# A change to a kernel

A Trainium2 kernel in raw Bass. Each change is traced through the code before it is run; then its result is given, and at the end why.

## The inputs

From the reference program:

~~~python
kernel_name = 'mk_xattn_ffn_d4_seqx_r8_6072d8'
~~~

The reference program's inputs, by name, type and shape:

~~~text
x: float32 [4, 512, 128]
ctx_1024: float32 [4, 32, 128]
mask_B_ik0: int32 [4]
mask_Bx1xSxS2_bk1: bool [4, 1, 512, 32]
L0_xattn_Wq: float32 [128, 512]
L0_xattn_Wk: float32 [128, 512]
L0_xattn_Wv: float32 [128, 512]
L0_xattn_Wo: float32 [512, 128]
L0_xattn_bo: float32 [128]
L0_ffn_gate_w: float32 [8, 128]
L0_ffn_gate_b: float32 [8]
L0_ffn_expert_bias: float32 [8]
L0_ffn_w1: float32 [8, 128, 512]
L0_ffn_b1: float32 [8, 512]
L0_ffn_w2: float32 [8, 512, 128]
L0_ffn_b2: float32 [8, 128]
L1_xattn_Wq: float32 [128, 128]
L1_xattn_Wk: float32 [128, 128]
L1_xattn_Wv: float32 [128, 128]
L1_xattn_Wo: float32 [128, 128]
L1_ffn_gate: float32 [128, 16]
L1_ffn_W1: float32 [16, 128, 256]
L1_ffn_b1: float32 [16, 256]
L1_ffn_W2: float32 [16, 256, 128]
L1_ffn_b2: float32 [16, 128]
L2_xattn_Wq: float32 [128, 128]
L2_xattn_bq: float32 [128]
L2_xattn_Wk: float32 [128, 128]
L2_xattn_bk: float32 [128]
L2_xattn_Wv: float32 [128, 128]
L2_xattn_bv: float32 [128]
L2_xattn_Wo: float32 [128, 128]
L2_xattn_bo: float32 [128]
L2_ffn_fast_b: float32 [16, 16]
L2_ffn_w_fc: float32 [512, 128]
L2_ffn_w_proj: float32 [128, 512]
L2_ffn_u: float32 [512, 16]
L2_ffn_v: float32 [16, 128]
L2_ffn_gate: float32 []
L3_xattn_Wq: float32 [128, 128]
L3_xattn_Wk: float32 [128, 128]
L3_xattn_Wv: float32 [128, 128]
L3_xattn_Wo: float32 [128, 128]
L3_ffn_signatures_raw: float32 [64, 128]
L3_ffn_knot_values: float32 [8]
L3_ffn_temperature: float32 [1]
L3_ffn_compress_w1: float32 [128, 32]
L3_ffn_compress_b1: float32 [32]
L3_ffn_compress_w2: float32 [32, 2]
L3_ffn_compress_b2: float32 [2]
L3_ffn_spline_w1: float32 [64, 2, 16]
L3_ffn_spline_b1: float32 [64, 16]
L3_ffn_spline_w2: float32 [64, 16, 1]
L3_ffn_spline_b2: float32 [64, 1]
L3_ffn_directions: float32 [64, 128]
L3_ffn_norm_gamma: float32 [128]
L3_ffn_norm_beta: float32 [128]
L3_ffn_output_scale: float32 [1]
~~~

## The kernel

This version passes the check below. Parts that the changes do not touch are left out, as marked.

~~~python
from contextlib import ExitStack
import concourse.bass as bass
from concourse import mybir
F32 = mybir.dt.float32
F32R = mybir.dt.float32r
U8 = mybir.dt.uint8
I32 = mybir.dt.int32
ALU = mybir.AluOpType
ACT = mybir.ActivationFunctionType
AX_X = mybir.AxisListType.X
P = 128
B, S, D = 4, 512, 128
W = S // P
SK = 32
H0, DH0, KW = 8, 64, 8
H, DH = 16, 8
HC = 4
VC = HC * DH + HC
EPS = 1e-5
BIG = 3.0e38
MOE = {1: (8, 4), 3: (16, 2)}
TOPK = {1: 1, 3: 3}
NEG3 = -1.0e9 * DH ** 0.5
KNOTS = 8
CL, TPC = 8, 8
NT = CL * TPC
T = B * W
GT = 4
BODY = 2 * GT
SLOT_TILES = {l: -(-(T * TOPK[l] + MOE[l][0] - 1) // BODY) * BODY for l in MOE}
RING = {l: 8 // MOE[l][1] for l in MOE}
GRID = 16
TAB = 4 * GRID + 1 + D
COMP = 32
def build(nc, A, out):
    ctx = ExitStack()
    with ctx:
        def sb(name, cols, parts=P, dt=F32):
            return ctx.enter_context(nc.sbuf_tensor(name, [parts, cols], dt))
        def sem(name):
            return ctx.enter_context(nc.semaphore(name))
        x = sb("x", B * S)
        bank = [ctx.enter_context(nc.psum_tensor(f"bank{i}", [P, 512], F32)) for i in range(8)]
        xT_ps, s_ps, e_ps, o_ps, y_ps = bank[0], bank[2:4], bank[4:6], [bank[6], bank[1]], bank[7]
        ident = sb("ident", P)
        ones = sb("ones", P)
# ... lines 47 to 56 left out
        xn = sb("xn", S)
        ctxT = sb("ctxT", B * SK)
        peT = sb("peT", SK)
        hcT = sb("hcT", B * SK)
        ctxR = sb("ctxR", B * P)
        b2all = sb("b2all", 16 * P)
# ... lines 63 to 72 left out
        AL = (2, 4, 6)
        wq = {l: sb(f"wq{l}", P) for l in AL}
        wk = {l: sb(f"wk{l}", P) for l in AL}
        wv = {l: sb(f"wv{l}", P) for l in AL}
        wo = {l: sb(f"wo{l}", P) for l in AL}
        bq, bk = sb("bq", 1), sb("bk", 1)
        bv_row = sb("bv_row", P, parts=1)
        kT = sb("kT", B * SK)
        kB = vZ[:, B * 512:2 * B * 512]
        aB = {2: VW0, 4: VW0, 6: sb("aB6", B * 512)}
        vB = {l: sb(f"vB{l}", B * 4 * VC) for l in AL}
        cap4 = sb("cap4", SK)
        cap6 = sb("cap6", B * W * SK)
        mask_u8 = sb("mask_u8", B * W * SK, dt=U8)
        neg3 = sb("neg3", B * W * SK)
        mx = sb("mx", 2 * H)
        e_sb = sb("e_sb", 2 * 512)
        eT = sb("eT", 2 * 512)
        p0, pT0 = e_sb[:, 0:2 * 256], eT[0:64, :]
        rs = sb("rs", 2 * H)
        on = sb("on", S)
        oT = sb("oT", S)
        xnT_all = sb("xnT_all", B * S)
        gw = {l: sb(f"gw{l}", MOE[l][0]) for l in MOE}
        gb = sb("gb", 8)
        eb = sb("eb", 8)
        b1 = {l: sb(f"b1_{l}", MOE[l][0] * MOE[l][1]) for l in MOE}
        r5 = sb("r5", 2 * S)
        lg3 = sb("lg3", T * 16)
        gates = {l: sb(f"gates{l}", T * MOE[l][0]) for l in MOE}
        gv = sb("gv", T * 16)
        ge = sb("ge", T * 16)
        gr = sb("gr", T * 16)
        gsel = sb("gsel", (T + 1) * 16)
        choice = [sb(f"choice{k}", T * 16) for k in range(3)]
        gk = sb("gk", 3 * T)
        gred = sb("gred", T * 2)
        tri = sb("tri", P)
        before = sb("before", 16 * 16)
        full = sb("full", 16)
        number = sb("number", 64, parts=1)
        ntile = sb("ntile", 16)
        first = sb("first", 16)
        ends = sb("ends", 16)
        base = sb("base", 16)
        cmp_ = sb("cmp_", 256)
        slot_at = sb("slot_at", T * 16)
        slot_of = [gv, ge, gr]
        slot_f = sb("slot_f", 3 * T)
        slots = sb("slots", 3 * T, dt=I32)
        esc = A0[0:1, 0:64 * 16]
        es_f = sb("es_f", 64, parts=1)
        es = sb("es", 64, parts=1, dt=I32)
        zero = sb("zero", GT * P)
        wall = sb("wall", 2 * 4096)
        WHALF = 4096
        w1s, w2s = e_sb, eT
        b1s = sb("b1s", 8 * 2)
        b2s = oT
# ... lines 132 to 163 left out
        oneT7 = eT[0:NT, 0:2 * S]
        h7 = e_sb[0:COMP, 0:2 * S]
        comp7 = sb("comp7", T * 2)
        par7 = kB[:, 0:T * (TAB - D)]
# ... lines 168 to 171 left out
        xn7 = vZ[:, 0:B * S]
        s_x = [sem(f"s_x{b}") for b in range(B)]
        s_c0 = sem("s_c0")
        s_ca = sem("s_ca")
        s_cm = sem("s_cm")
        s_c5 = sem("s_c5")
        s_c7 = sem("s_c7")
        s_set = sem("s_set")
        s_hc = sem("s_hc")
        s_pp = sem("s_pp")
        s_pv = sem("s_pv")
        s_pa = sem("s_pa")
        s_var = sem("s_var")
        s_rstd = sem("s_rstd")
        s_xn = sem("s_xn")
        s_xT = sem("s_xT")
        s_xnT = sem("s_xnT")
        s_k = sem("s_k")
        s_kT = sem("s_kT")
        s_v = sem("s_v")
        s_vB = sem("s_vB")
        s_kB = sem("s_kB")
        s_a = sem("s_a")
        s_aB = sem("s_aB")
        s_pw = sem("s_pw")
        s_bo = sem("s_bo")
        s_lg = sem("s_lg")
        s_cap = sem("s_cap")
        s_s = sem("s_s")
        s_sub = sem("s_sub")
        s_exp = sem("s_exp")
        s_e = sem("s_e")
        s_eT = sem("s_eT")
        s_o = sem("s_o")
        s_on = sem("s_on")
        s_oP = sem("s_oP")
        s_oT = sem("s_oT")
        s_y = sem("s_y")
        s_res = sem("s_res")
        s_s0, s_sub0, s_exp0, s_p0, s_pP0, s_pT0 = (sem(n) for n in (
            "s_s0", "s_sub0", "s_exp0", "s_p0", "s_pP0", "s_pT0"))
        s_g = sem("s_g")
        s_gsub = sem("s_gsub")
        s_gexp = sem("s_gexp")
        s_gate = sem("s_gate")
        s_rank = sem("s_rank")
        s_sel = sem("s_sel")
        s_slot = sem("s_slot")
        s_zero = sem("s_zero")
        s_wall = sem("s_wall")
        s_b2l = sem("s_b2l")
        s_sc_x = sem("s_sc_x")
        s_xs = [sem(f"s_xs{r}") for r in range(2)]
        s_xt = sem("s_xt")
        s_xc = sem("s_xc")
# ... lines 227 to 242 left out
        def tile_of(buf, i, n=P):
            return buf[:, i * n:(i + 1) * n]
        def one_bank(b):
            return bank[(0, 1, 6, 7)[b]]
        def table_bank(w):
            return bank[(2, 3, 4, 5, 0, 1, 6, 7)[w // 2]]
        def batch_of(b):
            return x[:, bass.ds(b * S, S)]
        res_before = {0: 0, 2: 4, 4: 8, 5: 12, 6: 16}
        att_before = {2: 0, 4: 4, 6: 8}
        moe_before = {1: 0, 3: 4}
        tile_before = {1: 0, 3: SLOT_TILES[1]}
        gather_before = {1: 0, 3: 16 * T * TOPK[1]}
        landed = {1: 16 * W * TOPK[1], 3: 16 * W * (TOPK[1] + TOPK[3])}
        def norm_no(l, b):
            return {(5, 0): 19, (4, 3): 20}.get((l, b), 4 * l + b)
        NSL = max(SLOT_TILES.values())
        xbuf = nc.dram_tensor("xbuf", (NSL * P, D), F32, kind="Internal").ap()
        ybuf = nc.dram_tensor("ybuf", (NSL * P, D), F32, kind="Internal").ap()
        def groups(buf):
            return buf.rearrange("(g w p) f -> p g w f", w=GT, p=P)
        loads = {}
        block = ctx.enter_context(nc.Block())
        @block.sync
        def _(sp):
            def load(s, dst, src):
                sp.dma_start(dst, src).then_inc(s, 16)
                loads[s.name] = loads.get(s.name, 0) + 16
            def rows(src, n=P):
                return src.partition_broadcast(n)
            load(s_c0, ctxT[:, :], A["ctxT"])
            load(s_c0, peT[:, :], A["peT"])
# ... lines 275 to 329 left out
            def group_load(l, g, r):
                sp.dma_start(xs[:, r * GT * P:(r + 1) * GT * P].rearrange("p (w f) -> p w f", w=GT),
                             groups(xbuf)[:, bass.ds(g, 1)].rearrange("p g w f -> p (g w) f")).then_inc(s_xs[r], 16)
            def group_store(l, g, r):
                sp.dma_start(groups(ybuf)[:, bass.ds(g, 1)].rearrange("p g w f -> p (g w) f"),
                             ys[:, r * GT * P:(r + 1) * GT * P].rearrange("p (w f) -> p w f", w=GT)).then_inc(s_ys[r], 16)
            for l in MOE:
                E, C = MOE[l]
# ... lines 338 to 342 left out
                else:
                    sp.wait_ge(s_gad, 4)
                    load(s_wall, wall[:, 0:E * C * P].rearrange("p (e f) -> p e f", e=E), A[f"w1_{l}"].rearrange("e p f -> p e f"))
                    load(s_wall, wall[:, WHALF:WHALF + E * C * P].rearrange("p (e f) -> p e f", e=E), A[f"w2_{l}"].rearrange("e p f -> p e f"))
                load(s_b2l, b2all[:, 0:E * P], rows(A["L0_ffn_b2" if l == 1 else "L1_ffn_b2"].rearrange("e f -> (e f)")))
                sp.wait_ge(s_sc_x, gather_before[l] + 16 * T * TOPK[l])
                for r in range(2):
# ... lines 350 to 363 left out
            sp.wait_ge(s_out, 16 * B)
        @block.gpsimd
        def _(pool):
            nc.gpsimd.memset(mhalf[:, :], -0.5).then_inc(s_set, 1)
            nc.gpsimd.memset(onerow[:, :], 1.0).then_inc(s_set, 1)
            nc.gpsimd.memset(ones[:, :], 1.0).then_inc(s_res, 1)
            nc.gpsimd.memset(vZ[:, :], 0.0).then_inc(s_set, 1)
            nc.gpsimd.memset(neg3[:, :], NEG3).then_inc(s_set, 1)
            nc.gpsimd.memset(cap6[:, :], BIG).then_inc(s_set, 1)
            nc.gpsimd.memset(zero[:, :], 0.0).then_inc(s_set, 1)
            nc.gpsimd.memset(gsel[:, :], 0.0).then_inc(s_set, 1)
            pool.wait_ge(s_set, 7)
            pool.wait_ge(s_res, 1)
            def power(n):
                pool.wait_ge(s_var, n + 1)
                if n:
                    pool.wait_ge(s_xn, n)
                nc.gpsimd.tensor_scalar(nmr[:, :], mv[:, 0:2 * W:2], -1.0, None, ALU.mult)
                nc.gpsimd.tensor_tensor(rstd[:, :], veps[:, :], mhalf[:, :], ALU.pow).then_inc(s_pw, 1)
                pool.wait_ge(s_pw, n + 1)
                nc.gpsimd.tensor_tensor(nmr[:, :], nmr[:, :], rstd[:, :], ALU.mult).then_inc(s_rstd, 1)
            def scatter(l):
                pool.wait_ge(s_slot, 1 if l == 1 else 2)
                pool.wait_ge(s_zero, loads["s_zero"])
                for k in range(TOPK[l]):
                    for t in range(T):
                        c = k * T + t
                        nc.gpsimd.indirect_dma_start(xbuf[0:SLOT_TILES[l] * P], bass.IndirectOffsetOnAxis(slots[:, c:c + 1], 0), tile_of(xn_all, t), None).then_inc(s_sc_x, 16)
            def gather(l, b, part):
                K = TOPK[l]
                for t in (b * W + 2 * part, b * W + 2 * part + 1):
                    for k in range(K):
                        c = k * T + t
                        nc.gpsimd.indirect_dma_start(tile_of(yg, t * K + k), None, ybuf[0:SLOT_TILES[l] * P], bass.IndirectOffsetOnAxis(slots[:, c:c + 1], 0)).then_inc(s_gat[b], 16)
            def add_bo(b):
                pool.wait_ge(s_xn, norm_no(4, b) + 1)
                nc.gpsimd.tensor_tensor(tile_of(x, b, S).rearrange("p (w f) -> p w f", w=W),
                                        tile_of(x, b, S).rearrange("p (w f) -> p w f", w=W),
                                        bo4[:, :].unsqueeze(1).to_broadcast([P, W, D]), ALU.add).then_inc(s_bo, 1)
            for n in range(2 * B):
                power(n)
            for l in MOE:
                scatter(l)
                for r in range(2):
                    pool.wait_ge(s_ys[r], 16 * (tile_before[l] + SLOT_TILES[l]) // BODY)
                gather(l, 0, 0)
                gather(l, 0, 1)
                for b in range(1, B):
                    gather(l, b, 0)
                    power(4 * l + 3 + b)
                    gather(l, b, 1)
                    if l == 3:
                        add_bo(b - 1)
                if l == 1:
                    for n in range(11, 16):
                        power(n)
                else:
                    power(norm_no(5, 0))
                    power(norm_no(4, 3))
                    add_bo(B - 1)
                    for n in range(21, 24):
                        power(n)
            for n in range(24, 32):
                power(n)
            pool.wait_ge(s_c7, loads["s_c7"])
            for b in range(B):
                pool.wait_ge(s_res, 21)
                nc.gpsimd.tensor_tensor(tile_of(xb7, b, S).rearrange("p (w f) -> p w f", w=W),
                                        tile_of(x, b, S).rearrange("p (w f) -> p w f", w=W),
                                        beta[:, :].unsqueeze(1).to_broadcast([P, W, D]), ALU.add).then_inc(s_xb, 1)
            for b in range(B):
                pool.wait_ge(s_var, 32 + b + 1)
                nc.gpsimd.tensor_tensor(rstd[:, :], veps[:, :], mhalf[:, :], ALU.pow).then_inc(s_rstd, 1)
        @block.vector
        def _(dve):
            v = nc.vector
            def bn(n, src):
                for w in range(W):
                    v.bn_stats(stats[:, w * 6:w * 6 + 6], src(w))
                dve.drain()
                if n:
                    dve.wait_ge(s_rstd, n)
                for w in range(W):
                    v.bn_aggr(mv[:, 2 * w:2 * w + 2], stats[:, w * 6:w * 6 + 6])
                dve.drain()
                v.tensor_scalar_add(veps[:, :], mv[:, 1:2 * W:2], EPS).then_inc(s_var, 1)
            def stats_of(n, b):
                dve.drain()
                bn(n, lambda w: tile_of(x, b * W + w))
            def normed(n, b, dst=None):
                dve.wait_ge(s_rstd, n + 1)
                if n:
                    dve.wait_ge(s_xT, n)
                for w in range(W):
                    i = v.tensor_scalar(tile_of(xn if dst is None else dst, w), tile_of(x, b * W + w), mv[:, 2 * w:2 * w + 1],
                                        rstd[:, w:w + 1], ALU.subtract, ALU.mult)
                i.then_inc(s_xn, 1)
            def norm(n, b, dst=None):
                stats_of(n, b)
                normed(n, b, dst)
            def add_y(layer, b):
                k = res_before[layer]
                dve.wait_ge(s_y, b + (k + 1))
                if layer == 4:
                    dve.wait_ge(s_bo, b + 1)
                y = o_ps[b % 2] if layer == 5 else y_ps
                v.tensor_tensor(tile_of(x, b, S), tile_of(x, b, S), y[:, :], ALU.add).then_inc(s_res, 1)
            dve.wait_ge(s_x[0], 16)
            norm(0, 0)
            dve.wait_ge(s_c0, loads["s_c0"])
            v.tensor_tensor(hcT[:, :].rearrange("p (b j) -> p b j", b=B), ctxT[:, :].rearrange("p (b j) -> p b j", b=B),
                            peT[:, :].unsqueeze(1).to_broadcast([P, B, SK]), ALU.add)
            v.tensor_copy(ctxR[:, :].rearrange("p (b r j) -> p b r j", b=B, r=HC),
                          ctxT[:, :].rearrange("p (b j) -> p b j", b=B).unsqueeze(2).to_broadcast([P, B, HC, SK])).then_inc(s_hc, 1)
            dve.wait_ge(s_pp, 1)
            v.tensor_copy(kT0[:, :], bank[0][:, :]).then_inc(s_pv, 1)
# ... lines 480 to 496 left out
            def prepare(l):
# ... lines 498 to 503 left out
                if l == 4:
                    v.tensor_reduce(wqs[:, 0:1], wq[l][:, :], AX_X, ALU.add)
                    dve.drain()
                    v.tensor_tensor(wqs[:, 1:2], bq[:, :], wqs[:, 0:1], ALU.subtract)
# ... lines 508 to 511 left out
                for b in range(B):
                    v.tensor_tensor(kB[:, b * 512:(b + 1) * 512].rearrange("p (h j) -> p h j", h=H),
                                    kT[:, b * SK:(b + 1) * SK].unsqueeze(1).to_broadcast([P, H, SK]),
                                    mask16[:, :].unsqueeze(2).to_broadcast([P, H, SK]), ALU.mult).then_inc(s_kB, 1)
                dve.wait_ge(s_v, i_l + 1)
                vb = vB[l][:, :].rearrange("p (t c) -> p t c", c=VC)
# ... lines 518 to 521 left out
            def ternary(wt, s0, parts):
# ... lines 523 to 536 left out
                dve.drain()
                v.tensor_tensor(ab[:, :], ab[:, :], t5[:, :], ALU.subtract).then_inc(s_pv, 1)
            def prepare5(stage):
                if stage == 0:
                    dve.wait_ge(s_c5, loads["s_c5"])
                    ternary(wfc, 0, 4)
                elif stage == 1:
                    dve.wait_ge(s_pp, 9)
                    v.tensor_copy(wfcT[:, :], bank[0][:, :])
                    ternary(wpj, 0, 1)
                elif stage == 2:
                    dve.wait_ge(s_pp, 10)
                    v.tensor_copy(wpjT[:, :], bank[1][:, :]).then_inc(s_pv, 1)
                    dve.wait_ge(s_pp, 11)
                    v.tensor_copy(t1[:, :], bank[0][0:16, 0:P]).then_inc(s_pv, 1)
                else:
                    dve.wait_ge(s_pp, 12)
                    v.scalar_tensor_tensor(wfcT[:, :], bank[1][:, :], gate5[:, 0:1], wfcT[:, :], ALU.mult, ALU.add).then_inc(s_pv, 1)
            def prepare7():
# ... lines 556 to 558 left out
                dve.drain()
                v.tensor_tensor(sgq[:, 0:NT], sgq[:, 0:NT], sgq[:, NT:2 * NT], ALU.subtract)
                dve.drain()
                v.tensor_tensor(sgq[:, 0:NT], sgq[:, 0:NT], raw[:, :], ALU.subtract)
                dve.drain()
                sigs = rhs7[:, CL:CL + NT]
# ... lines 565 to 574 left out
                dve.drain()
                v.tensor_tensor(rhs7[:, 0:CL], rhs7[:, 0:CL], csum[:, CL:2 * CL], ALU.subtract)
                v.tensor_tensor(dknots[:, 0:KNOTS - 1], knots[:, 1:KNOTS], knots[:, 0:KNOTS - 1], ALU.subtract)
                v.tensor_scalar(temp[:, 1:2], temp[:, 0:1], 1e-6, None, ALU.add)
                dve.drain()
# ... lines 580 to 583 left out
            def w_scores(b):
                s = s_ps[b % 2][:, 0:256].rearrange("p (g j) -> p g j", j=KW)
                dve.wait_ge(s_s0, b + 1)
                v.tensor_reduce(m0[:, :], s, AX_X, ALU.max)
                dve.drain()
                v.tensor_tensor(tile_of(p0, b % 2, 256).rearrange("p (g j) -> p g j", j=KW), s,
                                m0[:, :].unsqueeze(2).to_broadcast(wide), ALU.subtract).then_inc(s_sub0, 1)
            def w_probs(b):
                e = tile_of(p0, b % 2, 256).rearrange("p (g j) -> p g j", j=KW)
                dve.wait_ge(s_exp0, b + 1)
                v.tensor_reduce(r0[:, :], e, AX_X, ALU.add)
                dve.drain()
                v.reciprocal(r0[:, :], r0[:, :])
                dve.drain()
                v.tensor_tensor(e, e, r0[:, :].unsqueeze(2).to_broadcast(wide), ALU.mult).then_inc(s_p0, 1)
            for b in range(1, B):
                dve.wait_ge(s_x[b], 16)
            norm(1, 1)
            w_scores(0)
            norm(2, 2)
            w_scores(1)
            w_probs(0)
            norm(3, 3)
            w_scores(2)
            w_probs(1)
            add_y(0, 0)
            w_scores(3)
            w_probs(2)
            norm(4, 0, tile_of(xn_all, 0, S))
            add_y(0, 1)
            w_probs(3)
            norm(5, 1, tile_of(xn_all, 1, S))
            add_y(0, 2)
            norm(6, 2, tile_of(xn_all, 2, S))
            add_y(0, 3)
            norm(7, 3, tile_of(xn_all, 3, S))
            def max_sub(l, t):
                g = att_before[l] * W + t
                s = s_ps[t % 2][:, :].rearrange("p (h j) -> p h j", h=H)
                m = mx[:, (t % 2) * H:(t % 2 + 1) * H]
                dve.wait_ge(s_s, g + 1)
                if l == 4 and t % W == 0:
                    v.tensor_tensor(s[0:SK], s[0:SK], cap4[0:SK, :].unsqueeze(1).to_broadcast([SK, H, SK]), ALU.min)
                    dve.drain()
                if l == 6:
                    v.tensor_tensor(s, s, cap6[:, t * SK:(t + 1) * SK].unsqueeze(1).to_broadcast([P, H, SK]), ALU.min)
                    dve.drain()
                v.tensor_reduce(m, s, AX_X, ALU.max)
                dve.drain()
                if t >= 2:
                    dve.wait_ge(s_e, g - 1)
                v.tensor_tensor(tile_of(e_sb, t % 2, 512).rearrange("p (h j) -> p h j", h=H), s,
                                m.unsqueeze(2).to_broadcast([P, H, SK]), ALU.subtract).then_inc(s_sub, 1)
            def normalise(l, p):
                g = att_before[l] * W + 2 * p
                o = o_ps[p % 2][:, 0:8 * VC].rearrange("p (c v) -> p c v", c=8)
                r = rs[:, :].rearrange("p (c h) -> p c h", c=8)
                dve.wait_ge(s_o, g + 2)
                v.reciprocal(r, o[:, :, HC * DH:VC])
                dve.drain()
                if p % 2 == 0 and p:
                    dve.wait_ge(s_oP, att_before[l] + p // 2)
                v.tensor_tensor(tile_of(on, p % 2, 2 * P).rearrange("p (c h d) -> p c h d", c=8, h=HC),
                                o[:, :, 0:HC * DH].rearrange("p c (h d) -> p c h d", h=HC),
                                r.unsqueeze(3).to_broadcast([P, 8, HC, DH]), ALU.mult).then_inc(s_on, 1)
            def period(l, t):
                if 0 <= t + 1 < T:
                    max_sub(l, t + 1)
                if t >= 3 and t % 2 and t < T + 3:
                    normalise(l, (t - 3) // 2)
                if l == 2 and t in (3, 7):
                    b = (t + 5) // W
                    add_experts(1, b)
                    stats_of(norm_no(2, b), b)
                if l == 4 and t in (2, 6, 10):
                    b = (t + 2) // W
                    add_experts(3, b)
                    stats_of(norm_no(4, b), b)
                if l == 6 and t == 1:
                    stats_of(norm_no(6, 3), 3)
                if t >= 8 and t % W == 0 and t < 8 + T:
                    b = t // W - 2
                    add_y(l, b)
                    stats_of(norm_no(l + 1, b), b)
            def first_largest(one, vals, n):
                w_ = [P, T, n]
                most, first = gred[:, 0:T], gred[:, T:2 * T]
                v.tensor_reduce(most, vals, AX_X, ALU.max)
                dve.drain()
                v.tensor_tensor(one, vals, most.unsqueeze(2).to_broadcast(w_), ALU.is_equal)
                dve.drain()
                v.tensor_tensor(one, one, desc[:, 16 - n:16].unsqueeze(1).to_broadcast(w_), ALU.mult)
                dve.drain()
                v.tensor_reduce(first, one, AX_X, ALU.max)
                dve.drain()
                v.tensor_tensor(one, one, first.unsqueeze(2).to_broadcast(w_), ALU.is_equal)
                dve.drain()
            def gating(l):
                E, C = MOE[l]
                w_ = [P, T, E]
                def three(buf):
                    return buf[:, 0:T * E].rearrange("p (w e) -> p w e", w=T)
                logit = three(bank[1] if l == 1 else lg3)
                gout = three(gates[l])
                if l == 1:
                    dve.wait_ge(s_g, B)
                else:
                    dve.wait_ge(s_lg, B)
                if l == 1:
# ... lines 693 to 698 left out
                    v.tensor_copy(three(gsel), three(choice[0])).then_inc(s_sel, 1)
                    return
                most, total = gred[:, 0:T], gred[:, T:2 * T]
                v.tensor_reduce(most, logit, AX_X, ALU.max)
                dve.drain()
                v.tensor_tensor(three(gv), logit, most.unsqueeze(2).to_broadcast(w_), ALU.subtract).then_inc(s_gsub, 1)
                dve.wait_ge(s_gexp, 1)
                v.tensor_reduce(total, three(gv), AX_X, ALU.add)
                dve.drain()
                v.reciprocal(total, total)
# ... lines 709 to 739 left out
            def route(l):
                E, C = MOE[l]
                K, NS = TOPK[l], SLOT_TILES[l]
                rank = bank[2][:, 0:T * E].rearrange("p (t e) -> p t e", e=E)
                total = bank[2][:, T * E:(T + 1) * E]
                dve.wait_ge(s_rank, 1 if l == 1 else 2)
                over = cmp_[:, 0:E * 16].rearrange("p (e m) -> p e m", e=E)
                v.tensor_tensor(over, total.unsqueeze(2).to_broadcast([P, E, 16]), full[:, :].unsqueeze(1).to_broadcast([P, E, 16]), ALU.is_gt)
# ... lines 748 to 775 left out
            def add_experts(l, b):
                K = TOPK[l]
# ... lines 778 to 790 left out
            def moe(l):
                E, C = MOE[l]
                tb, R, n = tile_before[l], RING[l], MOE[l][1] * P
                def add_bias(s, u):
                    dve.wait_ge(s_my, s + (tb + 1))
                    v.tensor_tensor(tile_of(ys, u), bank[6 + u % 2][:, 0:P], tile_of(b2s, u % 4), ALU.add).then_inc(s_yb, 1)
# ... lines 797 to 826 left out
            def v_loads(src, E):
                _, values = nc.values_load_multi_w_load_instructions(src, engines=(mybir.EngineType.DVE,), min_val=0, max_val=E - 1,
                                                                        skip_runtime_bounds_check_because="a minimum on the chip bounds them")
                return values
# ... lines 831 to 847 left out
            def squares(b):
                for c in range(4):
                    r = tile_of(r5, c % 2, S)
                    dve.wait_ge(s_r5, b * 4 + (c + 1))
                    v.tensor_tensor(tile_of(h_sb, (b % 2) * 4 + c, S), r, r, ALU.mult).then_inc(s_q5, 1)
# ... lines 853 to 866 left out
            def c7_(i):
                return c7[:, i * T * 8:(i + 1) * T * 8]
            def per_tile(i):
                return c7_(i).rearrange("p (w n) -> p w n", w=T)
# ... lines 871 to 893 left out
            def scaled(b):
                dve.wait_ge(s_sc, b + 1)
                v.tensor_scalar(tile_of(sc7, b, W * n_sc), s_ps[b % 2][:, 0:W * n_sc], temp[:, 1:2], 88.0, ALU.mult, ALU.min).then_inc(s_sg, 1)
            def sigmoid(b):
                s = tile_of(sc7, b, W * n_sc)
                dve.wait_ge(s_ex, b + 1)
                v.tensor_scalar(s, s, 1.0, None, ALU.add)
                dve.drain()
                v.reciprocal(s, s)
                dve.drain()
                v.tensor_scalar(s, s, float(KNOTS - 1), None, ALU.mult)
# ... lines 905 to 933 left out
            def half(buf, hf, n):
                return buf[:, hf * (T // 2) * n:(hf + 1) * (T // 2) * n].rearrange("p (w n) -> p w n", n=n)
            for hf in range(2):
# ... lines 937 to 946 left out
                dve.drain()
                v.scalar_tensor_tensor(g, g, 0.0, par[:, ws, 3 * GRID:4 * GRID], ALU.max, ALU.mult)
                dve.drain()
                m = mag7[:, ws]
                v.tensor_reduce(m, g, AX_X, ALU.add)
                dve.drain()
                v.tensor_tensor(m, m, par[:, ws, 4 * GRID], ALU.add)
# ... lines 954 to 959 left out
            for b in range(B):
# ... lines 961 to 964 left out
                for w in range(W):
                    v.tensor_scalar(tile_of(y, w), tile_of(y, w), mv[:, 2 * w:2 * w + 1], rstd[:, w:w + 1], ALU.subtract, ALU.mult)
                dve.drain()
                y3 = y.rearrange("p (w f) -> p w f", w=W)
# ... lines 969 to 973 left out
        def _(act):
            a = nc.scalar
            def copy_xT(n, dst):
                act.wait_ge(s_xT, n + 1)
                a.copy(dst, xT_ps[:, :]).then_inc(s_xnT, 1)
            def all_of(b):
                return tile_of(xnT_all, b, S)
            def w_exp(b):
                act.wait_ge(s_sub0, b + 1)
                p = tile_of(p0, b % 2, 256)
                a.activation(p, p, ACT.Exp, scale=DH0 ** -0.5).then_inc(s_exp0, 1)
            def w_copy(b):
                act.wait_ge(s_pP0, b + 1)
                a.copy(tile_of(pT0, b % 2, 512), e_ps[b % 2][0:64, :]).then_inc(s_pT0, 1)
            copy_xT(0, all_of(0))
            copy_xT(1, all_of(1))
# ... lines 990 to 998 left out
            copy_xT(4, all_of(0))
            w_copy(3)
            copy_xT(5, all_of(1))
            copy_xT(6, all_of(2))
            copy_xT(7, all_of(3))
            def normed(l, b):
                n = norm_no(l, b)
                act.wait_ge(s_rstd, n + 1)
                act.wait_ge(s_xT, n)
                dst = {3: tile_of(xn_all, b, S), 7: tile_of(xn7, b, S)}.get(l, xn)
                for w in range(W):
                    i = a.activation(tile_of(dst, w), tile_of(x, b * W + w), ACT.Identity, bias=nmr[:, w:w + 1], scale=rstd[:, w:w + 1])
                i.then_inc(s_xn, 1)
            def turned(l, b):
                n = norm_no(l, b)
                act.wait_ge(s_xT, n + 1)
                if l == 4:
                    a.activation(all_of(b), xT_ps[:, :], ACT.Identity, bias=ones[:, 0:1]).then_inc(s_xnT, 1)
                else:
                    a.copy(all_of(b), xT_ps[:, :]).then_inc(s_xnT, 1)
            def exp(l, t):
                act.wait_ge(s_sub, att_before[l] * W + t + 1)
                e = tile_of(e_sb, t % 2, 512)
                a.activation(e, e, ACT.Exp, scale=1.0 if l == 2 else DH ** -0.5).then_inc(s_exp, 1)
            def copy(l, t):
                act.wait_ge(s_e, att_before[l] * W + t + 1)
                a.copy(tile_of(eT, t % 2, 512), e_ps[t % 2][:, :]).then_inc(s_eT, 1)
            def copy_o(l, b):
                act.wait_ge(s_oP, att_before[l] + b + 1)
                a.copy(oT[:, :], y_ps[:, :]).then_inc(s_oT, 1)
            def copy_logits(b):
                act.wait_ge(s_g, B + b + 1)
                a.copy(lg3[:, b * 64:(b + 1) * 64], xT_ps[:, 0:64]).then_inc(s_lg, 1)
            def period(l, t):
                if l == 2 and t in (1, 5, 9):
                    turned(2, (t + 3) // W)
                if l == 6 and t == 4:
                    turned(6, 3)
                if t >= 11 and t % W == 3 and t < 11 + T and not (l == 4 and t == 11):
                    turned(l + 1, (t - 11) // W)
                if l == 4 and t == 10:
                    turned(5, 0)
                if l == 2 and t >= 13 and t % W == 1:
                    copy_logits((t - 13) // W)
                if 0 <= t < T:
                    copy(l, t)
                if 0 <= t + 1 < T:
                    exp(l, t + 1)
                if t >= 6 and t % W == 2 and t < 6 + T:
                    copy_o(l, (t - 6) // W)
                if l == 2 and t in (0, 4, 8):
                    normed(2, (t + 4) // W)
                if l == 4 and t in (2, 6, 10):
                    normed(4, (t + 2) // W)
                    turned(4, (t + 2) // W)
                if l == 6 and t == 2:
                    normed(6, 3)
                if t >= 9 and t % W == 1 and t < 9 + T:
                    normed(l + 1, (t - 9) // W)
            def prepare(l, stage):
                i_l = AL.index(l)
                if stage == 0:
                    if l == 2:
                        act.wait_ge(s_ca, loads["s_ca"])
                    act.wait_ge(s_k, i_l + 1)
                    if l == 4:
                        a.activation(kT[:, :], bank[0][:, 0:P], ACT.Identity, bias=bk[:, 0:1]).then_inc(s_kT, 1)
                    else:
                        a.copy(kT[:, :], bank[0][:, 0:P]).then_inc(s_kT, 1)
                else:
                    b = stage - 1
                    act.wait_ge(s_a, 4 * i_l + b + 1)
                    a.copy(aB[l][:, b * 512:(b + 1) * 512], bank[b % 2][:, :]).then_inc(s_aB, 1)
            def moe(l):
                E, C = MOE[l]
                tb, R = tile_before[l], RING[l]
                def rows(s, u, early):
                    act.wait_ge(s_xt, s + (tb + 1))
                    if not early or tb:
                        act.wait_ge(s_hh, s + (tb - 1))
                    a.copy(tile_of(xsT, u % 2), bank[4 + u % 2][:, 0:P]).then_inc(s_xc, 1)
                def relu(s, u, early):
                    act.wait_ge(s_hh, s + (tb + 1))
                    if not early or tb:
                        act.wait_ge(s_my, s + (tb - 1))
                    for c in range(C):
                        i = a.activation(hT[:, (u % 2) * 512 + c * P:(u % 2) * 512 + (c + 1) * P], bank[2 + u % 2][:, c * P:(c + 1) * P],
                                         ACT.Relu, bias=b1s[:, (u % R) * C + c:(u % R) * C + c + 1])
                    i.then_inc(s_hr, 1)
                def body(i, peeled):
                    for u in range(BODY):
                        s = i * BODY + u
                        rows(s, u, peeled and u < 2)
                        if not peeled or u >= 1:
                            relu(s - 1, (u - 1) % BODY, peeled and u < 3)
                body(0, True)
                with act.Fori(1, SLOT_TILES[l] // BODY) as i:
                    body(i, False)
                relu(SLOT_TILES[l] - 1, BODY - 1, False)
                normed(l + 1, 0)
                turned(l + 1, 0)
            act.wait_ge(s_cm, loads["s_cm"])
            for stage in range(5):
                prepare(2, stage)
            moe(1)
            for t in range(-1, 26):
                period(2, t)
            act.wait_ge(s_gsub, 1)
            a.activation(gv[:, :], gv[:, :], ACT.Exp).then_inc(s_gexp, 1)
            for stage in range(5):
                prepare(4, stage)
            for stage in range(5):
                prepare(6, stage)
            moe(3)
            def relu5(b):
                for c in range(4):
                    act.wait_ge(s_h5, b * 4 + (c + 1))
                    if b or c >= 2:
                        act.wait_ge(s_q5, b * 4 + (c - 1))
                    a.activation(tile_of(r5, c % 2, S), bank[2 + c][:, :], ACT.Relu).then_inc(s_r5, 1)
            for t in range(-1, 18):
                period(4, t)
            relu5(0)
            for t in (18, 19):
                period(4, t)
            relu5(1)
            period(4, 21)
            relu5(2)
            period(4, 23)
            normed(6, 0)
            turned(6, 0)
            relu5(3)
            normed(6, 1)
            turned(6, 1)
            normed(6, 2)
            period(6, -1)
            turned(6, 2)
            for t in range(24):
                period(6, t)
            act.wait_ge(s_c7, loads["s_c7"])
            for b in range(B):
                act.wait_ge(s_sg, b + 1)
                e = tile_of(sc7, b, W * (CL + NT))
                a.activation(e, e, ACT.Exp).then_inc(s_ex, 1)
            for b in range(B):
                act.wait_ge(s_hc7, b + 1)
                if b >= 2:
                    act.wait_ge(s_cp7, b - 1)
                a.activation(tile_of(h7, b % 2, S), bank[4 + b][0:COMP, :], ACT.Gelu, bias=cb1[:, 0:1]).then_inc(s_hg7, 1)
            act.wait_ge(s_cb7, 1)
            a.activation(comp7[:, :], comp7[:, :], ACT.Tanh).then_inc(s_th7, 1)
            for b in range(B):
                act.wait_ge(s_ohP, b + 1)
                a.copy(tile_of(oneT7, b % 2, S), one_bank(b)[0:NT, :]).then_inc(s_ohT, 1)
                for w in range(2 * b, 2 * b + 2):
                    act.wait_ge(s_tb, w + 1)
                    a.copy(par7[:, 2 * w * (TAB - D):(2 * w + 2) * (TAB - D)].rearrange("p (w n) -> p w n", w=2),
                           table_bank(2 * w)[:, 0:2 * TAB].rearrange("p (w n) -> p w n", w=2)[:, :, 0:TAB - D]).then_inc(s_par, 1)
        @block.tensor
        def _(pe):
            mm = nc.tensor.matmul
            pe.wait_ge(s_c0, loads["s_c0"])
            pe.wait_ge(s_hc, 1)
# ... lines 1162 to 1181 left out
            def transposes(n, src=None):
                pe.wait_ge(s_xn, n + 1)
                if not (isinstance(n, int) and n == 0):
                    pe.wait_ge(s_xnT, n)
                for w in range(W):
                    i = nc.tensor.transpose(tile_of(xT_ps, w), tile_of(xn if src is None else src, w), ident[:, :])
                i.then_inc(s_xT, 1)
            def bias_then(layer):
                if layer in bo_row:
                    mm(y_ps[:, :], onerow[0:1, :], bo_row[layer][0:1, :], start=True, stop=False, skip_group_check=True)
            def y_matmul(layer, w, lhsT, rhs, first=True, last=True):
                biased = layer in bo_row
                return mm(tile_of(y_ps, w), lhsT, rhs, start=(first and not biased), stop=last, skip_group_check=biased)
            def w_scores(b):
                pe.wait_ge(s_xnT, b + 1)
                for w in range(W):
                    i = mm(s_ps[b % 2][:, w * 64:(w + 1) * 64], tile_of(xnT_all, b * W + w), A0[:, (b * W + w) * 64:(b * W + w + 1) * 64], start=True, stop=True)
                i.then_inc(s_s0, 1)
            def w_turn(b):
                pe.wait_ge(s_p0, b + 1)
                for w in range(W):
                    i = nc.tensor.transpose(e_ps[b % 2][0:64, w * P:(w + 1) * P], p0[:, (b % 2) * 256 + w * 64:(b % 2) * 256 + (w + 1) * 64], ident[:, :])
                i.then_inc(s_pP0, 1)
            def w_out(b):
                pe.wait_ge(s_res, b + 1)
                bias_then(0)
                pe.wait_ge(s_pT0, b + 1)
                for w in range(W):
                    i = y_matmul(0, w, pT0[:, (b % 2) * 512 + w * P:(b % 2) * 512 + (w + 1) * P], VW0[0:64, (b * W + w) * P:(b * W + w + 1) * P])
                i.then_inc(s_y, 1)
            def logits(l, b):
                E = MOE[l][0]
                pe.wait_ge(s_xnT, 4 * l + b + 1)
                for w in range(W):
                    t = b * W + w
                    i = mm(bank[1][:, t * E:(t + 1) * E] if l == 1 else xT_ps[:, w * E:(w + 1) * E], tile_of(xnT_all, t), gw[l][:, :], start=True, stop=True)
                i.then_inc(s_g, 1)
            pe.wait_ge(s_pv, 8)
# ... lines 1220 to 1231 left out
            w_out(1)
            transposes(4, tile_of(xn_all, 0, S))
            w_turn(3)
            w_out(2)
            transposes(5, tile_of(xn_all, 1, S))
            pe.wait_ge(s_cm, loads["s_cm"])
            logits(1, 0)
            w_out(3)
            transposes(6, tile_of(xn_all, 2, S))
            logits(1, 1)
            transposes(7, tile_of(xn_all, 3, S))
            logits(1, 2)
            logits(1, 3)
            def turn_x(l, b):
                n = norm_no(l, b)
                src = {3: tile_of(xn_all, b, S), 7: tile_of(xn7, b, S)}.get(l, xn)
                pe.wait_ge(s_xn, n + 1)
                pe.wait_ge(s_xnT, n)
                if l == 3 and b:
                    pe.wait_ge(s_lg, b)
                for w in range(W):
                    i = nc.tensor.transpose(tile_of(xT_ps, w), tile_of(src, w), ident[:, :])
                i.then_inc(s_xT, 1)
            def scores(l, t):
                g = att_before[l] * W + t
                if t % W == 0:
                    pe.wait_ge(s_xnT, norm_no(l, t // W) + 1)
                if t >= 2:
                    pe.wait_ge(s_sub, g - 1)
                mm(s_ps[t % 2][:, :], tile_of(xnT_all, t), aB[l][:, (t // W) * 512:(t // W + 1) * 512], start=True, stop=True).then_inc(s_s, 1)
            def e_turn(l, t):
                pe.wait_ge(s_exp, att_before[l] * W + t + 1)
                for c in range(4):
                    i = nc.tensor.transpose(tile_of(e_ps[t % 2], c), e_sb[:, (t % 2) * 512 + c * P:(t % 2) * 512 + (c + 1) * P], ident[:, :])
                i.then_inc(s_e, 1)
            def outputs(l, t):
                p, at = t // 2, (t % 2) * 4 * VC
                pe.wait_ge(s_eT, att_before[l] * W + t + 1)
                if p >= 2:
                    pe.wait_ge(s_on, att_before[l] * 2 + p - 1)
                elif l == 6:
                    pe.wait_ge(s_res, res_before[6] + p)
                for c in range(4):
                    i = mm(o_ps[p % 2][:, at + c * VC:at + (c + 1) * VC],
                           eT[:, (t % 2) * 512 + c * P:(t % 2) * 512 + (c + 1) * P],
                           vB[l][:, ((t // W) * 4 + c) * VC:((t // W) * 4 + c + 1) * VC], start=True, stop=True)
                i.then_inc(s_o, 1)
            def o_turn(l, b):
                pe.wait_ge(s_on, att_before[l] * 2 + 2 * b + 2)
                pe.wait_ge(s_res, b + (res_before[l] + 1))
                for w in range(W):
                    i = nc.tensor.transpose(tile_of(y_ps, w), tile_of(on, w), ident[:, :])
                i.then_inc(s_oP, 1)
            def project(l, b):
                pe.wait_ge(s_oT, att_before[l] + b + 1)
                for w in range(W):
                    i = mm(tile_of(y_ps, w), tile_of(oT, w), wo[l][:, :], start=True, stop=True)
                i.then_inc(s_y, 1)
            def period(l, t):
                late = l == 4 and t in (2, 6, 10)
                if 0 <= t + 2 < T and not late:
                    scores(l, t + 2)
                if t >= 6 and t % W == 2 and t < 6 + T:
                    o_turn(l, (t - 6) // W)
                if 0 <= t < T:
                    e_turn(l, t)
                if t >= 7 and t % W == 3 and t < 7 + T:
                    project(l, (t - 7) // W)
                if 0 <= t - 1 < T:
                    outputs(l, t - 1)
                if l == 2 and t in (0, 4, 8):
                    turn_x(2, (t + 4) // W)
                if l == 6 and t == 3:
                    turn_x(6, 3)
                if t >= 10 and t % W == 2 and t < 10 + T:
                    turn_x(l + 1, (t - 10) // W)
                if l == 2 and t >= 12 and t % W == 0:
                    logits(3, (t - 12) // W)
                if late:
                    turn_x(4, (t + 2) // W)
                    scores(l, t + 2)
            def prepare(l, stage):
                i_l = AL.index(l)
                if stage == 0:
# ... lines 1316 to 1324 left out
                    i.then_inc(s_v, 1)
                else:
                    b = stage - 1
                    pe.wait_ge(s_kB, 4 * i_l + b + 1)
                    if b == 1:
                        pe.wait_ge(s_vB, i_l + 1)
                    elif b > 1:
                        pe.wait_ge(s_aB, 4 * i_l + b - 1)
                    mm(bank[b % 2][:, :], wq[l][:, :], kB[:, b * 512:(b + 1) * 512], start=True, stop=True).then_inc(s_a, 1)
# ... lines 1334 to 1347 left out
            def ranks(l):
                E = MOE[l][0]
                pe.wait_ge(s_sel, 1 if l == 1 else 2)
                mm(bank[2][:, 0:(T + 1) * E], tri[:, :], gsel[:, 0:(T + 1) * E], start=True, stop=False, skip_group_check=True)
                for t in range(T):
                    i = mm(bank[2][:, (t + 1) * E:(T + 1) * E].rearrange("p (n e) -> p n e", e=E), ones[:, :],
                           gsel[:, t * E:(t + 1) * E].unsqueeze(1).to_broadcast([P, T - t, E]), start=False, stop=(t == T - 1), skip_group_check=True)
                i.then_inc(s_rank, 1)
            def moe(l):
                E, C = MOE[l]
                tb, R = tile_before[l], RING[l]
                n = C * P
                def turn(i, s, u, early):
                    if u % GT == 0:
                        pe.wait_ge(s_xs[u // GT], i * 16 + (16 * (tb // BODY) + 16))
                    if not early or tb:
                        pe.wait_ge(s_xc, s + (tb - 1))
                    nc.tensor.transpose(bank[4 + u % 2][:, 0:P], tile_of(xs, u), ident[:, :]).then_inc(s_xt, 1)
                def hidden(s, u, early):
                    pe.wait_ge(s_wc, s + (tb + 1))
                    pe.wait_ge(s_xc, s + (tb + 1))
                    if not early or tb:
                        pe.wait_ge(s_hr, s + (tb - 1))
                    for c in range(C):
                        h = mm(tile_of(bank[2 + u % 2], c), w1s[:, (u % R) * n + c * P:(u % R) * n + (c + 1) * P], tile_of(xsT, u % 2), start=True, stop=True)
                    h.then_inc(s_hh, 1)
                def second(s, u, early):
                    pe.wait_ge(s_wd, s + (tb + 1))
                    pe.wait_ge(s_hr, s + (tb + 1))
                    if not early or tb:
                        pe.wait_ge(s_yb, s + (tb - 1))
                    for c in range(C):
                        y = mm(bank[6 + u % 2][:, 0:P], hT[:, (u % 2) * 512 + c * P:(u % 2) * 512 + (c + 1) * P],
                               w2s[:, (u % R) * n + c * P:(u % R) * n + (c + 1) * P], start=(c == 0), stop=(c == C - 1))
                    y.then_inc(s_my, 1)
                def body(i, peeled):
                    for u in range(BODY):
                        s = i * BODY + u
                        turn(i, s, u, peeled and u < 2)
                        if not peeled or u >= 1:
                            hidden(s - 1, (u - 1) % BODY, peeled and u < 3)
                        if not peeled or u >= 2:
                            second(s - 2, (u - 2) % BODY, peeled and u < 4)
# ... lines 1391 to 1413 left out
            def hidden5(b):
                pe.wait_ge(s_xnT, norm_no(5, b) + 1)
                for c in range(4):
                    if b:
                        pe.wait_ge(s_r5, b * 4 + (c - 3))
                    mm(bank[2 + c][:, :], tile_of(wfcT, c), tile_of(xnT_all, b, S), start=True, stop=True).then_inc(s_h5, 1)
            def second5(b):
                pe.wait_ge(s_q5, b * 4 + 4)
                if b < 2:
                    pe.wait_ge(s_on, 4 * B - 1 + b)
                else:
                    pe.wait_ge(s_res, b + res_before[5])
                for w in range(W):
                    for c in range(4):
                        k = (b % 2) * 4 + c
                        i = mm(tile_of(o_ps[b % 2], w), h_sb[:, k * S + w * P:k * S + (w + 1) * P], tile_of(wpjT, c), start=(c == 0), stop=(c == 3))
                i.then_inc(s_y, 1)
# ... lines 1431 to 1485 left out
def constants(np):
# ... lines 1487 to 1496 left out
    return {
        "tri": (rows[:, None] <= rows[None, :]).astype(f),
        "before": np.tile((e[None, :] < e[:, None]).astype(f).reshape(1, 256), (P, 1)),
        "full": np.tile(np.arange(16, dtype=f) * P, (P, 1)),
# ... lines 1501 to 1505 left out
        "desc": np.tile(np.arange(16, 0, -1).astype(f), (P, 1)),
        "cap4": np.where(k > q, f(-BIG), f(BIG)).astype(f),
    }
def kernel(**inputs):
# ... lines 1510 to 1512 left out
    I = {k: np.asarray(v) for k, v in inputs.items()}
    def lay(a):
        return np.ascontiguousarray(a)
    def by_chunk(w):
        return lay(w.reshape(-1, P, w.shape[1]).transpose(1, 0, 2).reshape(P, -1))
    A = constants(np)
# ... lines 1519 to 1526 left out
    A["bo0"] = lay(np.tile(I["L0_xattn_bo"], W)[None])
# ... lines 1528 to 1537 left out
    for l, name in ((1, "L0_ffn_"), (3, "L1_ffn_")):
        E, C = MOE[l]
# ... lines 1540 to 1552 left out
    handles = {k: nc.dram_tensor(f"in_{k}", a.shape, mybir.dt.from_np(a.dtype), kind="ExternalInput").ap() for k, a in A.items()}
    out = nc.dram_tensor("out_0", (B, S, D), F32, kind="ExternalOutput").ap()
# ... lines 1555 to 1558 left out
~~~

## The check

Each version is built for the chip and then run in the instruction-level simulator with its race detector on. The run must end, and the outputs must be finite and agree with the reference within bounds. A version can fail by a data race, a semaphore race, a deadlock, NaN or inf, wrong values, a read of memory that it has not written, or a refusal by the build. The simulator fills memory that was never written with NaN and refuses most reads of bytes that still belong to an earlier tile. The race detector takes semaphore waits and drains, with what follows from them, as order. Queue order serves between TensorE's matmuls and transposes, except in the row-tile case below; on another engine it does not order a compute instruction's write after an earlier compute instruction's read, whatever the distance. It also counts as data races, when nothing orders them, two engines on one PSUM bank and 32-partition quadrant, reads included; two matmuls from different row tiles of one tiling mode into one bank and quadrant; and two Pool instructions in which different Q7 cores both read or both write the same 16 partitions, the cores being counted from each operand's start partition. A wait on an engine's compute instruction covers its earlier compute instructions. Most reads of SBUF or PSUM bytes last written under another tensor's name are refused, padding included.

## Change 1, to the kernel above

~~~diff
--- before.py
+++ after.py
@@ -98,6 +98,7 @@
         eb = sb("eb", 8)
         b1 = {l: sb(f"b1_{l}", MOE[l][0] * MOE[l][1]) for l in MOE}
         r5 = sb("r5", 2 * S)
+        s_sb = sb("s_sb", 2 * 512)
         lg3 = sb("lg3", T * 16)
         gates = {l: sb(f"gates{l}", T * MOE[l][0]) for l in MOE}
         gv = sb("gv", T * 16)
@@ -196,6 +197,8 @@
         s_pw = sem("s_pw")
         s_bo = sem("s_bo")
         s_lg = sem("s_lg")
+        s_cs = sem("s_cs")
+        s_mn = sem("s_mn")
         s_cap = sem("s_cap")
         s_s = sem("s_s")
         s_sub = sem("s_sub")
@@ -423,8 +426,20 @@
                     add_bo(B - 1)
                     for n in range(21, 24):
                         power(n)
-            for n in range(24, 32):
+            def capped(t):
+                pool.wait_ge(s_cs, t + 1)
+                s = tile_of(s_sb, t % 2, 512).rearrange("p (h j) -> p h j", h=H)
+                nc.gpsimd.tensor_tensor(s, s, cap6[:, t * SK:(t + 1) * SK].unsqueeze(1).to_broadcast([P, H, SK]), ALU.min).then_inc(s_mn, 1)
+            for n in range(24, 27):
                 power(n)
+            for t in range(T):
+                capped(t)
+                if t == 3:
+                    power(27)
+                if t in (10, 14):
+                    power(28 + (t - 10) // W)
+            power(30)
+            power(31)
             pool.wait_ge(s_c7, loads["s_c7"])
             for b in range(B):
                 pool.wait_ge(s_res, 21)
@@ -619,14 +634,14 @@
             norm(7, 3, tile_of(xn_all, 3, S))
             def max_sub(l, t):
                 g = att_before[l] * W + t
-                s = s_ps[t % 2][:, :].rearrange("p (h j) -> p h j", h=H)
+                s = (tile_of(s_sb, t % 2, 512) if l == 6 else s_ps[t % 2][:, :]).rearrange("p (h j) -> p h j", h=H)
                 m = mx[:, (t % 2) * H:(t % 2 + 1) * H]
-                dve.wait_ge(s_s, g + 1)
+                if l == 6:
+                    dve.wait_ge(s_mn, t + 1)
+                else:
+                    dve.wait_ge(s_s, g + 1)
                 if l == 4 and t % W == 0:
                     v.tensor_tensor(s[0:SK], s[0:SK], cap4[0:SK, :].unsqueeze(1).to_broadcast([SK, H, SK]), ALU.min)
-                    dve.drain()
-                if l == 6:
-                    v.tensor_tensor(s, s, cap6[:, t * SK:(t + 1) * SK].unsqueeze(1).to_broadcast([P, H, SK]), ALU.min)
                     dve.drain()
                 v.tensor_reduce(m, s, AX_X, ALU.max)
                 dve.drain()
@@ -1023,6 +1038,12 @@
             def copy(l, t):
                 act.wait_ge(s_e, att_before[l] * W + t + 1)
                 a.copy(tile_of(eT, t % 2, 512), e_ps[t % 2][:, :]).then_inc(s_eT, 1)
+            def copy_s(t):
+                g = att_before[6] * W + t
+                act.wait_ge(s_s, g + 1)
+                if t >= 2:
+                    act.wait_ge(s_sub, g - 1)
+                a.copy(tile_of(s_sb, t % 2, 512), s_ps[t % 2][:, :]).then_inc(s_cs, 1)
             def copy_o(l, b):
                 act.wait_ge(s_oP, att_before[l] + b + 1)
                 a.copy(oT[:, :], y_ps[:, :]).then_inc(s_oT, 1)
@@ -1040,6 +1061,8 @@
                     turned(5, 0)
                 if l == 2 and t >= 13 and t % W == 1:
                     copy_logits((t - 13) // W)
+                if l == 6 and t + 2 < T:
+                    copy_s(t + 2)
                 if 0 <= t < T:
                     copy(l, t)
                 if 0 <= t + 1 < T:
@@ -1131,6 +1154,7 @@
             normed(6, 1)
             turned(6, 1)
             normed(6, 2)
+            copy_s(0)
             period(6, -1)
             turned(6, 2)
             for t in range(24):
@@ -1256,7 +1280,9 @@
                 g = att_before[l] * W + t
                 if t % W == 0:
                     pe.wait_ge(s_xnT, norm_no(l, t // W) + 1)
-                if t >= 2:
+                if t >= 2 and l == 6:
+                    pe.wait_ge(s_cs, t - 1)
+                elif t >= 2:
                     pe.wait_ge(s_sub, g - 1)
                 mm(s_ps[t % 2][:, :], tile_of(xnT_all, t), aB[l][:, (t // W) * 512:(t // W + 1) * 512], start=True, stop=True).then_inc(s_s, 1)
             def e_turn(l, t):
~~~

### Trace

1. Hunks in order.
   - `s_sb`: 1024 fp32 columns (4096 bytes per partition), two 512-column halves.
   - Semaphores `s_cs`, `s_mn`.
   - Pool: `capped(t)` takes the in-place min of an `s_sb` half with `cap6`. `power(24..31)` is interleaved with it.
   - Vector `max_sub`: layer 6 reads `s_sb` after `s_mn`. The min and its drain go.
   - Scalar: `copy_s(t)` moves bank 2 or 3 to `s_sb`, called once before `period(6, -1)` and then as `copy_s(t + 2)`.
   - TensorE `scores`: for l=6, t>=2 it waits on `s_cs` instead of `s_sub`.

2. Count the copies. `copy_s(0)` is explicit. `period(6,-1)` gives t=1, and `range(24)` with `t + 2 < T` gives 2 to 15. That is 16 increments of `s_cs`, in order. `capped(t)` waits t+1, giving 1 to 16, and raises `s_mn` to 16. `max_sub(6,t)` waits t+1, so every value is met exactly by its own trip.

3. Is the PSUM bank free for the next scores? `scores(6,2)` waits `s_cs` 1, after `copy_s(0)` read bank 2. `scores(6,9)` waits 8, after `copy_s(7)` on bank 3. `scores(6,15)` waits 14, after `copy_s(13)`. The read waits `s_s` g+1: 33 for t=0, 48 for t=15. Vector no longer touches these banks in layer 6, so write and read alternate under `pe.wait_ge(s_cs, t - 1)`.

4. Is an `s_sb` half overwritten while in use? `copy_s(t)` waits `s_sub` >= g-1 with g=32+t. For t=2 that is 33, the count after `max_sub(6,0)` (32 from layers 2 and 4, plus one). For t=15 it is 46, after `max_sub(6,13)`. That increment sits on the subtract, the last reader, and covers the earlier reduce. The subtract itself followed `s_mn`, so Pool's in-place access is finished too. First trips t=0,1 meet a fresh buffer that ACT fills in all 512 columns before Pool reads it.

5. Is Pool's instruction legal? Both inputs and the output lie in SBUF, fp32, starting at partition 0. The middle step-0 broadcast resembles `add_bo`. As the Trainium skill's GPSIMD page says, each core handles its own 16 partitions, so the in-place form names the same partitions for every core. PSUM, which that engine cannot reach, is avoided by the ACT copy.

6. Who makes `cap6` ready? Pool's memset comes early; later writers fall in lines left out around `prepare`. If Vector finishes it during preparation, Pool is behind it through `pool.wait_ge(s_var, 27)` in `power(26)`. The printed lines show no later writer.

7. Does the removed drain leave a hazard on `mx`? The reduce for t writes the half read by the subtract of t-2. `max_sub(t-1)` drained after its reduce, and that drain lies after the t-2 subtract. At t=0, layer 4's t=15 drain serves. The `e_sb` write still waits `s_e` for t>=2. For t=0 the chain `s_mn`, `s_cs`, `s_s` 33 reaches TensorE after the printed layer-4 turns.

8. What did TensorE lose by not waiting `s_sub`? `e_turn` waits `s_exp`, whose ACT instruction waited `s_sub` for the same t. `e_ps[t % 2]` was read by `copy(t-2)`, before `exp(t)` on ACT. `outputs` keeps `s_on` or `s_res`; `o_turn` keeps `s_res`. No printed write depended on the dropped value alone. TensorE's layer-7 use of banks 2 and 3 is left out; anything after `e_turn(6,15)` follows the last copy through `s_exp`, `s_sub`, `s_mn`, `s_cs`.

9. Deadlock at the start: ACT's `copy_s(0)` follows `normed(6,2)`, needing rstd 27 from `power(26)`. Pool runs 24, 25, 26 before `capped(0)`. Could Vector issue `max_sub(6,0)` before stats 26? Then Pool would wait for stats 26 and Vector for `capped(0)`. That Vector order is in lines left out. ACT places `normed(6,2)` immediately before the layer-6 period, which fits stats first. `copy_s(1)` before `turned(6,2)` needs `scores(6,1)`, which waits neither that turn nor `s_cs`.

10. Deadlock at n=27. Vector `period(6,1)` does `max_sub(2)`, then stats 27, and `period(6,2)` does `max_sub(3)`. Pool does `capped(2)`, `capped(3)`, `power(27)`. `capped(3)` needs `s_cs` 4 from ACT `period(6,1)`, which needs `s_sub` 34 (t=1). ACT then reaches `normed(6,3)` at t=2 after `copy_s(4)`, which needs `s_sub` 35 (t=2) and `scores(6,4)`, whose `s_cs` 3 is in hand. `exp(6,3)` needs `capped(3)`, already ahead of `power(27)`. The order holds.

11. Deadlock at n=28. Vector t=8: `max_sub(9)`, `add_y(6,0)`, stats 28. Pool: `capped(9)`, `capped(10)`, `power(28)`. `capped(10)` needs ACT t=8 `copy_s(10)`, with `s_sub` 41 from `max_sub(8)`. ACT t=9: `copy_s(11)` needs `max_sub(9)`; `exp(10)` needs `max_sub(10)`, fed by `capped(10)`; then `normed(7,0)` takes `power(28)`. `add_y(6,0)` needs `project` at TensorE t=7 and `copy_o` at ACT t=6, both earlier.

12. The tail: n=29 follows `capped(14)`, with stats at Vector t=12 and `normed(7,1)` at ACT t=13. `capped(14)` needs ACT t=12 only. Stats 30 and 31 come at t=16 and 20, after `capped(15)`. `scores(6,12)` at TensorE t=10 needs `s_xnT` 28 from `turned(6,3)` at ACT t=4. The waits form no cycle.

13. Values: copy, then min, then max and subtract, all fp32 as before. Space: the 4 KiB total cannot be formed, because many buffers are declared in lines left out; two semaphores are little against the 256 on the core, of which some are reserved.

14. Weighing: no fault follows from the printed lines. The riskiest new access is ACT's overwrite of `s_sb` beside Pool and Vector, closed by `act.wait_ge(s_sub, g - 1)`. Remaining doubt is the unseen Vector order before layer 6 and the SBUF total. The forecast is a pass.

Verdict before the run: it passes the check (chance of passing: 77 in 100).

### Result

The version was refused by the build.

~~~text
AssertionError: tensor_tensor on nc.gpsimd: min with in0 dt.float32, in1 dt.float32 and out dt.float32 has no Pool-engine datapath: with a floating-point out the Pool engine runs only pow, or add, subtract and mult on floating-point inputs (neuron-cc: NCC_IBIR766 "the Pool engine only supports pow/add/subtract/mult for float TensorTensor", or NCC_IXCG966 / NCC_IXCG083 when in0 is a 32- or 64-bit integer); use nc.vector.tensor_tensor
  line 1581, in kernel: build(nc, handles, out)
  line 368, in build: @block.gpsimd
  line 436, in _: capped(t)
  line 432, in capped: nc.gpsimd.tensor_tensor(s, s, cap6[:, t * SK:(t + 1) * SK].unsqueeze(1).to_broadcast([P, H, SK]), ALU.min).then_inc(s_mn, 1)
~~~

## Trying a fix

The message refuses the `nc.gpsimd.tensor_tensor` in `capped` (line 432, reached from `capped(t)` at line 436): operands and output are float32 and the operation is `ALU.min`, while Pool's float output allows only pow, add, subtract and mult. The change moved this min from Vector to Pool and set the fault off; no other printed Pool `tensor_tensor` uses min. A repair that keeps the work on Pool must mask by an allowed operation. An add does so if `cap6` holds 0 at open positions and `NEG3` at masked ones. Its printed fill is `BIG`; a left-out line likely lays `neg3` over it by `mask_u8`, so the fill must become 0. Near 2.83e9 fp32 steps by 256, so a score below 128 in magnitude added to `NEG3` gives `NEG3`, as min did. Returning the min to Vector would undo the change.

~~~diff
--- before.py
+++ after.py
@@ -373,5 +373,5 @@
             nc.gpsimd.memset(vZ[:, :], 0.0).then_inc(s_set, 1)
             nc.gpsimd.memset(neg3[:, :], NEG3).then_inc(s_set, 1)
-            nc.gpsimd.memset(cap6[:, :], BIG).then_inc(s_set, 1)
+            nc.gpsimd.memset(cap6[:, :], 0.0).then_inc(s_set, 1)
             nc.gpsimd.memset(zero[:, :], 0.0).then_inc(s_set, 1)
             nc.gpsimd.memset(gsel[:, :], 0.0).then_inc(s_set, 1)
@@ -430,5 +430,5 @@
                 pool.wait_ge(s_cs, t + 1)
                 s = tile_of(s_sb, t % 2, 512).rearrange("p (h j) -> p h j", h=H)
-                nc.gpsimd.tensor_tensor(s, s, cap6[:, t * SK:(t + 1) * SK].unsqueeze(1).to_broadcast([P, H, SK]), ALU.min).then_inc(s_mn, 1)
+                nc.gpsimd.tensor_tensor(s, s, cap6[:, t * SK:(t + 1) * SK].unsqueeze(1).to_broadcast([P, H, SK]), ALU.add).then_inc(s_mn, 1)
             for n in range(24, 27):
                 power(n)
~~~

The add has the operand form of `add_bo`, which Pool already runs, so the refusal should go. No count, wait or buffer changes, and the buffers are declared before the refused line, so space likely fits. The main risk is the left-out preparation of `cap6`: wrong values follow if it depends on `BIG`. A second is a deadlock before layer 6, if Vector issues `max_sub(6, 0)` ahead of stats 26. Both look unlikely. Chance of passing: 80 in 100.

The patched version passed the check.

The run confirms that Pool's add is accepted and that the waits and buffers hold under the check; the patched version was not run on a chip. The patch cures the fault and keeps the change whole: masking stays on Pool and no wait is added. It gives up the cap's exactness for masked scores of magnitude 128 or more. That `neg3` is laid over `cap6` was a guess at left-out lines, which the passing values support.

## Why change 1 failed

The deciding rule comes from the builder's assertion: on Pool the ALU operation must suit the operand dtypes, and this is tested while the kernel is traced, before any wait counts. Before the change the same min stood in `max_sub` as `v.tensor_tensor(s, s, cap6[...], ALU.min)`. Issuing it on the Vector engine protected it there.

On a chip. The build refuses this version, so no program exists and nothing reaches a chip.

The trace in hindsight. Step 5 asked "Is Pool's instruction legal?" and closed it on memory space, dtype, start partition and the core map. It tested the access pattern and never the ALU operation. Its precedent, "The middle step-0 broadcast resembles `add_bo`", concerns only the broadcast: `add_bo` runs `ALU.add`, so it says nothing of `ALU.min` on Pool.

The printed code gave a hint. Every `nc.gpsimd.tensor_tensor` printed in the kernel before the change uses `ALU.pow`, `ALU.mult` or `ALU.add`, while the mins with `cap4` and `cap6` in `max_sub` and the min in `scaled` are all on `v`. That should have left the question open. The rule itself is stated in the message.

Step 9 inferred the Vector order before layer 6 from the ACT order. That supports a likelihood and no more, since the deciding lines are left out. The patched version keeps the change's waits and passed, so the check met no deadlock there.

The counts in steps 2 to 4 hold, but the build of the failing version stops before they matter.

To carry over. When a change moves an elementwise instruction to GpSimd, check the ALU operation together with the dtypes, as well as memory space and shape: by this message a float-output `tensor_tensor` there may only be pow, or add, subtract or mult on floating-point inputs, so a float `tensor_tensor` min has to stay on the Vector engine or be recast in an allowed operation, with its constants changed to match.
